# A change to a kernel

A Trainium2 kernel in raw Bass. Each change is traced through the code before it is run; then its result is given, and at the end why.

## The inputs

From the reference program:

~~~python
kernel_name = 'mk_adj_preln_d2_adj_r2_4e5a16'
_drawn_inputs = setup_inputs
def setup_inputs(seed: int=0):
    np.random.seed(seed)
    _w = jnp.asarray
    def _rec_inputs():
        import jax
        import jax.numpy as jnp
        _gk = jax.random.key(seed)
        x = -0.000929 + 1 * jax.random.normal(jax.random.fold_in(_gk, 1), (8192, 128), jnp.float32)
        _w = (1.0 + jnp.arange(8192, dtype=jnp.float32)) ** (-0.5)
        _w = _w / _w.mean()
        _pij = jnp.clip(0.000488281 * _w[:, None] * _w[None, :], 0.0, 1.0)
        _a = jax.random.uniform(jax.random.fold_in(_gk, 2), (8192, 8192)) < _pij
        _a = jnp.logical_or(_a, jnp.eye(8192, dtype=bool))
        _af = _a.astype(jnp.float32)
        _af = _af * jax.random.uniform(jax.random.fold_in(_gk, 3), (8192, 8192), jnp.float32, 0.05, 1)
        adj = _af
        return (x, adj)
    x, adj = _rec_inputs()
    def _L0_gnn_setup():
        import jax, jax.numpy as jnp
        import numpy as np
        CUTOFF = 0.5
        key = jax.random.key(seed)
        k_z, k_d, k_w, k_mu, k_sg = jax.random.split(key, 5)
        N, D_IN, D_OUT = (4096, 128, 128)
        z = jax.random.normal(k_z, (N, D_IN), dtype=jnp.float32)
        dist_matrix = jax.random.uniform(k_d, (N, N), dtype=jnp.float32)
        W = jax.random.normal(k_w, (D_IN, D_OUT), dtype=jnp.float32)
        B = jnp.zeros((D_OUT,), dtype=jnp.float32)
        mu = jax.random.normal(k_mu, (1,), dtype=jnp.float32)
        sigma = jax.random.normal(k_sg, (1,), dtype=jnp.float32)
        return {'z': z, 'dist_matrix': dist_matrix, 'W': W, 'B': B, 'mu': mu, 'sigma': sigma}
    _L0_gnn_all = _L0_gnn_setup()
    _L0_gnn_in = {k: v for k, v in _L0_gnn_all.items() if k in ('W', 'B', 'mu', 'sigma')}
    del _L0_gnn_all
    def _L1_gnn_setup():
        import jax, jax.numpy as jnp
        import numpy as np
        N = 4096
        C_IN = 128
        C_OUT = 128
        key = jax.random.key(seed)
        k1, k2, k3, k4 = jax.random.split(key, 4)
        x = jax.random.normal(k1, (N, C_IN), dtype=jnp.float32)
        adj = jax.random.uniform(k2, (N, N), dtype=jnp.float32)
        mask = jax.random.uniform(k3, (N, N), dtype=jnp.float32)
        W = jax.random.normal(k4, (C_OUT, C_IN), dtype=jnp.float32) * (1.0 / np.sqrt(C_IN))
        return {'x': x, 'adj': adj, 'mask': mask, 'W': W}
    _L1_gnn_all = _L1_gnn_setup()
    _L1_gnn_in = {k: v for k, v in _L1_gnn_all.items() if k in ('W',)}
    del _L1_gnn_all
    return {'x': x, 'adj': adj, 'L0_gnn_W': _L0_gnn_in['W'], 'L0_gnn_B': _L0_gnn_in['B'], 'L0_gnn_mu': _L0_gnn_in['mu'], 'L0_gnn_sigma': _L0_gnn_in['sigma'], 'L1_gnn_W': _L1_gnn_in['W']}
def setup_inputs(seed=0):
    import zlib
    import numpy as np
    out = dict(_drawn_inputs(seed))
    spreads = {'L0_gnn_B': (0.0, 0.8)}
    factors = {'L0_gnn_W': 7.581}
    for name, (base, spread) in spreads.items():
        noise = np.random.default_rng([zlib.crc32(name.encode()), seed]).standard_normal(out[name].shape)
        drawn = base * np.exp(spread * noise) if base else spread * noise
        out[name] = jnp.asarray(drawn.astype(out[name].dtype))
    for name, factor in factors.items():
        out[name] = (out[name] * factor).astype(out[name].dtype)
    return out
~~~

## The kernel

This version passes the check below.

~~~python
from contextlib import ExitStack
import concourse.bass as bass
from concourse import mybir
ALU = mybir.AluOpType
ACT = mybir.ActivationFunctionType
F32 = mybir.dt.float32
P = 128
D = 128
N = 8192
CHUNK = 512
NC = N // CHUNK
G = CHUNK // P
TILE = G * CHUNK
A_RING = 5
S_RING = 7
Q_RING = 3
XA_RING = 4
LN_EPS = 1e-5
CUTOFF = 0.5
TINY = 2.0 ** -60
QUOTA = [0, 4, 7, 9] + [12] * 12
S_STEPS = NC * NC
H2_STEP = 9
class Chain:
    def __init__(self, index, row, sources, final):
        self.index, self.row, self.sources, self.final = index, row, sources, final
class Item:
    def __init__(self, row, source, chain, step):
        self.row, self.source, self.chain, self.step = row, source, chain, step
        self.own = chain is None
def best_row(c, limit, done):
    found = None
    for row in range(NC):
        left = [J for J in range(limit) if (row, J) not in done]
        if row in (c - 1, c) or not left:
            continue
        key = (row < c, len(left), -row if row < c else row)
        if found is None or key > found[0]:
            found = key, row, left
    return found
def merged(a, b):
    out, n = [], len(a) + len(b)
    ia = 0
    for k in range(n):
        if (ia < len(a) and ia * n <= k * len(a)) or k - ia >= len(b):
            out.append(a[ia])
            ia += 1
        else:
            out.append(b[k - ia])
    return out
def make_plan():
    done, chains, items, order = set(), [], [], []
    for c in range(NC):
        own = [J for J in range(c) if (c, J) not in done][-QUOTA[c]:] if QUOTA[c] else []
        need = QUOTA[c] - len(own)
        late = []
        while need > 0:
            found = best_row(c, 1 if c == 1 else c - 1, done)
            if found is None:
                break
            _, row, left = found
            chain = Chain(len(chains), row, left[:need], False)
            chains.append(chain)
            late += [(row, J, chain) for J in chain.sources]
            need -= len(chain.sources)
            done.update((row, J) for J in chain.sources)
        done.update((c, J) for J in own)
        picked = merged([(c, J, None) for J in own[:-1]], late)
        if own:
            picked.append((c, own[-1], None))
        if c == 1:
            picked = picked[-1:] + picked[:-1]
            places = [H2_STEP + 2 * k for k in range(len(picked))]
        else:
            places = [(2 * k + 1) * NC // (2 * len(picked)) for k in range(len(picked))]
        at = dict(zip(places, picked))
        rest = iter(J for J in range(NC) if J not in own)
        order.append([at[i][1] if i in at and at[i][2] is None else next(rest) for i in range(NC)])
        items += [Item(row, J, chain, c * NC + i) for i, (row, J, chain) in sorted(at.items())]
    ends = []
    for row in range(NC):
        chain = Chain(len(chains), row, [J for J in range(NC) if (row, J) not in done], True)
        chains.append(chain)
        ends.append(chain)
    tail = [(ch, J) for ch in ends[:2] for J in ch.sources[:-1]]
    tail += [(ch, ch.sources[-1]) for ch in ends[:2]]
    tail += [(ch, J) for ch in ends[2:] for J in ch.sources]
    items += [Item(ch.row, J, ch, S_STEPS + k) for k, (ch, J) in enumerate(tail)]
    return chains, items, order
CHAINS, ITEMS, ORDER = make_plan()
STEPS = S_STEPS + len([it for it in ITEMS if it.step >= S_STEPS])
AT_STEP = [[] for _ in range(STEPS + 8)]
for m, it in enumerate(ITEMS):
    it.m = m
    AT_STEP[it.step].append(it)
LOADS = []
S_LOAD = [None] * S_STEPS
for s in range(STEPS):
    if s < S_STEPS:
        S_LOAD[s] = len(LOADS)
        LOADS.append((s, None))
    for it in AT_STEP[s]:
        if it.own:
            it.load = S_LOAD[s]
            LOADS[it.load] = (s, it)
        else:
            it.load = len(LOADS)
            LOADS.append((None, it))
Q_COUNT = {"dve": 0, "act": 0}
for it in ITEMS:
    if it.step >= S_STEPS:
        it.by = "act" if it.m % 2 else "dve"
    else:
        it.by = "act" if it.m % 4 == 3 and it.row != it.source else "dve"
    if it.row == it.source:
        it.by = "dve"
    Q_COUNT[it.by] += 1
    it.squares = Q_COUNT[it.by]
for it in ITEMS:
    peers = [x for x in ITEMS if x.chain is it.chain and x.row == it.row]
    it.first, it.last = it is peers[0], it is peers[-1]
OWN_LAST = {it.row: it.m for it in ITEMS if it.own and it.last}
for ch in CHAINS:
    mine = [it for it in ITEMS if it.chain is ch]
    ch.begin, ch.end, ch.last_m = mine[0].step, mine[-1].step, mine[-1].m
    ch.before = [x for x in CHAINS[:ch.index] if x.row == ch.row]
EVENTS = sorted([(ch.end + 2, 1, ch.row, ch) for ch in CHAINS if not ch.final]
                + [(NC * (c + 1) + 4, 0, c, None) for c in range(NC)], key=lambda e: e[:3])
STORES = {}
for n, (_, _, row, ch) in enumerate(EVENTS):
    STORES.setdefault(row, []).append((n, ch))
def state_before(ch):
    found = None
    for n, other in STORES[ch.row]:
        if other is ch:
            break
        if ch.final or n < [k for k, o in STORES[ch.row] if o is ch][0]:
            found = n
    return found
def prior_of(c):
    mine = [n for n, ch in STORES[c]]
    k = [ch for n, ch in STORES[c]].index(None)
    return mine[k - 1] if k else None
EVENT_INDEX = {(row, None if ch is None else ch.index): n for n, (_, _, row, ch) in enumerate(EVENTS)}
PRIORS = [c for c in range(NC) if prior_of(c) is not None]
def gnn_program(nc, xT, adjT, W0, B0, mu, sigma, W1T, outT):
    with ExitStack() as ctx:
        def sb(name, shape):
            return ctx.enter_context(nc.sbuf_tensor(name, shape, F32))
        def bank(name):
            return ctx.enter_context(nc.psum_tensor(name, [P, CHUNK], F32))
        def sem(name):
            return ctx.enter_context(nc.semaphore(name))
        acc_dram = nc.dram_tensor("acc_dram", [D, N], F32).ap()
        h1 = sb("h1", [P, NC * G, D])
        h2 = sb("h2", [P, NC * G, D])
        rings = sb("rings", [P, (A_RING + Q_RING + S_RING) * TILE])
        a_ring, q_ring, s_ring = 0, A_RING, A_RING + Q_RING
        x_buf = [sb(f"x_buf{n}", [D, CHUNK]) for n in range(2)]
        xa_buf = [sb(f"xa_buf{n}", [D, CHUNK]) for n in range(XA_RING)]
        square_buf = [sb("square_buf", [D, CHUNK]), xa_buf[0]]
        normed_buf = [sb("normed_buf", [D, CHUNK]), xa_buf[1]]
        rstd_buf = sb("rstd_buf", [D, CHUNK])
        y_buf = sb("y_buf", [D, CHUNK])
        rstd_columns = sb("rstd_columns", [P, NC * G])
        bias_rows = sb("bias_rows", [P, D])
        w0 = sb("w0", [D, D])
        w1 = sb("w1", [D, D])
        centre_w = sb("centre_w", [D, D])
        mean_of = sb("mean_of", [D, D])
        eye = sb("eye", [P, P])
        small = sb("small", [P, 16])
        mu_c, sigma_c, inv_mu, neg_2c, var2, inv_var2, neg_k, c_sq, exp_bias, tiny_c, eps_c = (
            small[:, n:n + 1] for n in range(11))
        p_l1 = [bank("p_l1a"), bank("p_l1b")]
        p_own = [bank("p_own0"), bank("p_own1")]
        p_x = [bank("p_x0"), bank("p_x1")]
        p_stat = bank("p_stat")
        p_proj = bank("p_proj")
        p_node_stat = [p_stat, p_x[0], p_x[1], p_own[1]]
        p_node_proj = [p_proj, p_own[0]]
        a_loaded = [sem(f"a_loaded{n}") for n in range(A_RING)]
        x_loaded = [sem("x_loaded0"), sem("x_loaded1")]
        weights_loaded = sem("weights_loaded")
        params_loaded = sem("params_loaded")
        param_step = sem("param_step")
        eye_zeroed = sem("eye_zeroed")
        eye_ready = sem("eye_ready")
        diag_marked = sem("diag_marked")
        premasked = sem("premasked")
        ln_done = sem("ln_done")
        recip_done = sem("recip_done")
        squared = sem("squared")
        sens_done = sem("sens_done")
        s_used = sem("s_used")
        q_plain = sem("q_plain")
        q_by = {"dve": sem("q_by_dve"), "act": sem("q_by_act")}
        q_used = sem("q_used")
        node_centred = sem("node_centred")
        node_squared = sem("node_squared")
        node_var = sem("node_var")
        node_log = sem("node_log")
        node_rstd = sem("node_rstd")
        node_relu = sem("node_relu")
        node_projected = sem("node_projected")
        h1_ready = sem("h1_ready")
        x1_added = sem("x1_added")
        row_centred = sem("row_centred")
        row_squared = sem("row_squared")
        row_var = sem("row_var")
        row_log = sem("row_log")
        row_rstd = sem("row_rstd")
        row_normed = sem("row_normed")
        row_projected = sem("row_projected")
        h2_ready = sem("h2_ready")
        prior_added = sem("prior_added")
        y_ready = sem("y_ready")
        y_stored = sem("y_stored")
        prior_loaded = sem("prior_loaded")
        xa_loaded = [sem(f"xa_loaded{n}") for n in range(XA_RING)]
        xa_added = sem("xa_added")
        xa_stored = [sem(f"xa_stored{n}") for n in range(XA_RING)]
        def tile(ring, slot):
            return rings[:, (ring + slot) * TILE:(ring + slot + 1) * TILE]
        def block_of(ring, slot, g):
            start = (ring + slot) * TILE + g * CHUNK
            return rings[:, start:start + CHUNK]
        def diagonal(ring, slot):
            start = (ring + slot) * TILE
            v = rings[:, start:start + G * (CHUNK + P)]
            return v.rearrange("p (g n) -> p g n", g=G)[:, :, 0:P]
        def columns(dram, c):
            return dram[:, c * CHUNK:(c + 1) * CHUNK]
        def a_rounds(load):
            return 16 * (load // A_RING + 1)
        block = ctx.enter_context(nc.Block())
        @block.sync
        def _(sp):
            def load_tile(n):
                if n >= A_RING:
                    s, it = LOADS[n - A_RING]
                    if s is not None:
                        sp.wait_ge(premasked, s + 1)
                    if it is not None:
                        sp.wait_ge(q_by[it.by], it.squares)
                s, it = LOADS[n]
                row, J = (s // NC, ORDER[s // NC][s % NC]) if s is not None else (it.row, it.source)
                sp.dma_start(tile(a_ring, n % A_RING), adjT[row * NC + J, :, :]).then_inc(
                    a_loaded[n % A_RING], 16)
            def load_nodes(n):
                if n >= 2:
                    sp.wait_ge(node_centred, n - 1)
                sp.dma_start(x_buf[n % 2][:, :], columns(xT, n)).then_inc(x_loaded[n % 2], 16)
            def load_residual(c):
                if c < 2:
                    sp.wait_ge(node_centred, NC)
                else:
                    sp.wait_ge(row_centred, c - 1)
                if c == 2:
                    sp.wait_ge(y_stored, 16)
                if c > 2:
                    sp.wait_ge(y_ready, c - 2)
                sp.dma_start(x_buf[c % 2][:, :], columns(xT, c)).then_inc(x_loaded[c % 2], 16)
            def store_y(c):
                if c == 0:
                    sp.wait_ge(x1_added, 1)
                else:
                    sp.wait_ge(y_ready, c)
                sp.dma_start(columns(acc_dram, c), (x_buf[0] if c == 0 else y_buf)[:, :]).then_inc(
                    y_stored, 16)
            def wait_state(n):
                _, _, row, ch = EVENTS[n]
                if ch is None:
                    sp.wait_ge(y_stored, 16 * (row + 1))
                else:
                    sp.wait_ge(xa_stored[ch.index % XA_RING], 16 * (ch.index // XA_RING + 1))
            def load_prior(c):
                if c > 1:
                    sp.wait_ge(y_stored, 16 * c)
                wait_state(prior_of(c))
                sp.dma_start(y_buf[:, :], columns(acc_dram, c)).then_inc(prior_loaded, 16)
            def load_state(ch):
                if state_before(ch) is None:
                    return
                k = ch.index
                if k >= XA_RING:
                    sp.wait_ge(xa_stored[k % XA_RING], 16 * (k // XA_RING))
                wait_state(state_before(ch))
                sp.dma_start(xa_buf[k % XA_RING][:, :], columns(acc_dram, ch.row)).then_inc(
                    xa_loaded[k % XA_RING], 16)
            def store_chain(ch):
                sp.wait_ge(xa_added, ch.index + 1)
                sp.dma_start(columns(outT if ch.final else acc_dram, ch.row),
                             xa_buf[ch.index % XA_RING][:, :]).then_inc(xa_stored[ch.index % XA_RING], 16)
            load_tile(0)
            load_nodes(0)
            load_tile(1)
            load_nodes(1)
            sp.dma_start(mu_c, mu.partition_broadcast(P)).then_inc(params_loaded, 16)
            sp.dma_start(sigma_c, sigma.partition_broadcast(P)).then_inc(params_loaded, 16)
            sp.dma_start(w0[:, :], W0).then_inc(weights_loaded, 16)
            sp.dma_start(w1[:, :], W1T).then_inc(weights_loaded, 16)
            sp.dma_start(bias_rows[:, :], B0.partition_broadcast(P)).then_inc(weights_loaded, 16)
            n = 2
            for s in range(STEPS + 8):
                c, i = divmod(s, NC)
                for ch in CHAINS:
                    if s == ch.end + (3 if ch.final else 5):
                        store_chain(ch)
                if c >= 1 and i == 8 and c <= NC:
                    store_y(c - 1)
                if s == NC + 1:
                    load_residual(0)
                if i == 9 and 1 <= c < NC:
                    load_residual(c)
                if i == 10 and c in PRIORS:
                    load_prior(c)
                for ch in CHAINS:
                    if s == (ch.begin if ch.final else ch.end + 1):
                        load_state(ch)
                if s >= STEPS:
                    continue
                last = max([S_LOAD[s]] if s < S_STEPS else [], default=0)
                last = max([last] + [it.load for it in AT_STEP[s]])
                while n <= last:
                    load_tile(n)
                    n += 1
                if 2 <= s < NC:
                    load_nodes(s)
        @block.tensor
        def _(pe):
            def l1(t):
                c, i = divmod(t, NC)
                J = ORDER[c][i]
                if c == 0:
                    pe.wait_ge(h1_ready, J + 1)
                if i == 0 and c >= 2:
                    pe.wait_ge(x1_added, c - 1)
                pe.wait_ge(sens_done, t + 1)
                for g in range(G):
                    last = pe.matmul(p_l1[c % 2][:, :], h1[:, J * G + g, :], block_of(s_ring, t % S_RING, g),
                                     start=(i == 0 and g == 0), stop=(i == NC - 1 and g == G - 1))
                last.then_inc(s_used, 1)
            def l2(it):
                if it.first and it.own:
                    if it.row >= 3:
                        pe.wait_ge(y_ready, it.row - 2)
                elif it.first and it.chain.index >= 2:
                    pe.wait_ge(xa_added, it.chain.index - 1)
                pe.wait_ge(h2_ready, it.source + 1)
                pe.wait_ge(q_by[it.by], it.squares)
                out = p_own[it.row % 2] if it.own else p_x[it.chain.index % 2]
                for g in range(G):
                    last = pe.matmul(out[:, :], h2[:, it.source * G + g, :], block_of(q_ring, it.m % Q_RING, g),
                                     start=(it.first and g == 0), stop=(it.last and g == G - 1))
                last.then_inc(q_used, 1)
            def centre_nodes(n):
                pe.wait_ge(x_loaded[n % 2], 16 * (n // 2 + 1))
                if n >= 4:
                    pe.wait_ge(node_rstd, n - 3)
                pe.matmul(p_node_stat[n % 4][:, :], centre_w[:, :], x_buf[n % 2][:, :], start=True,
                          stop=True).then_inc(node_centred, 1)
            def node_variances(n):
                pe.wait_ge(node_squared, n + 1)
                for g in range(G):
                    last = pe.matmul(p_node_stat[n % 4][:, g:g + 1],
                                     square_buf[n % 2][:, g * P:(g + 1) * P], mean_of[:, 0:1],
                                     start=True, stop=True)
                last.then_inc(node_var, 1)
            def project_nodes(n):
                pe.wait_ge(node_relu, n + 1)
                if n == 0:
                    pe.wait_ge(weights_loaded, 48)
                if n >= 2:
                    pe.wait_ge(h1_ready, n - 1)
                for g in range(G):
                    last = pe.matmul(p_node_proj[n % 2][:, g * P:(g + 1) * P],
                                     normed_buf[n % 2][:, g * P:(g + 1) * P], w0[:, :],
                                     start=True, stop=True)
                last.then_inc(node_projected, 1)
            def centre_row(c):
                pe.wait_ge(x1_added, c + 1)
                if c >= 1:
                    pe.wait_ge(row_normed, c)
                pe.matmul(p_stat[:, :], centre_w[:, :], x_buf[c % 2][:, :], start=True,
                          stop=True).then_inc(row_centred, 1)
            def variance_row(c):
                pe.wait_ge(row_squared, c + 1)
                if c >= 1:
                    pe.wait_ge(h2_ready, c)
                pe.matmul(p_proj[:, :], mean_of[:, :], square_buf[0][:, :], start=True,
                          stop=True).then_inc(row_var, 1)
            def project_row(c):
                pe.wait_ge(row_normed, c + 1)
                for g in range(G):
                    last = pe.matmul(p_proj[:, g * P:(g + 1) * P],
                                     normed_buf[0][:, g * P:(g + 1) * P], w1[:, :],
                                     start=True, stop=True)
                last.then_inc(row_projected, 1)
            pe.wait_ge(param_step, 4)
            centre_nodes(0)
            for s in range(NC):
                if s + 1 < NC:
                    centre_nodes(s + 1)
                if s >= 2:
                    project_nodes(s - 2)
                if s >= 4:
                    l1(s - 4)
                node_variances(s)
            project_nodes(NC - 2)
            l1(NC - 4)
            project_nodes(NC - 1)
            for t in range(NC - 3, NC):
                l1(t)
            for s in range(NC + 3, STEPS + 8):
                c, i = divmod(s, NC)
                if i == 4 and c <= NC:
                    centre_row(c - 1)
                if i == 8 and c < NC or s == S_STEPS + 7:
                    project_row(c - 1)
                if s - 3 < S_STEPS:
                    l1(s - 3)
                if i == 6 and c <= NC:
                    variance_row(c - 1)
                if s - 1 < STEPS:
                    for it in AT_STEP[s - 1]:
                        l2(it)
        @block.vector
        def _(dve):
            steps = [0]
            def small_step(instruction):
                steps[0] += 1
                instruction.then_inc(param_step, 1)
                dve.wait_ge(param_step, steps[0])
            dve.memset(eye[:, :], 0.0).then_inc(eye_zeroed, 1)
            small_step(dve.memset(tiny_c, TINY))
            small_step(dve.memset(mean_of[:, :], 1.0 / D))
            small_step(dve.memset(eps_c, LN_EPS))
            dve.wait_ge(eye_ready, 1)
            small_step(dve.tensor_tensor(centre_w[:, :], eye[:, :], mean_of[:, :], ALU.subtract))
            def constants():
                dve.wait_ge(params_loaded, 32)
                small_step(dve.reciprocal(inv_mu, mu_c))
                small_step(dve.tensor_scalar(neg_2c, inv_mu, -2.0, None, ALU.mult))
                small_step(dve.tensor_tensor(var2, sigma_c, sigma_c, ALU.mult))
                small_step(dve.tensor_scalar(var2, var2, 2.0, None, ALU.mult))
                small_step(dve.reciprocal(inv_var2, var2))
                small_step(dve.tensor_scalar(neg_k, inv_var2, -1.0, None, ALU.mult))
                small_step(dve.tensor_tensor(c_sq, inv_mu, inv_mu, ALU.mult))
                small_step(dve.tensor_tensor(exp_bias, c_sq, neg_k, ALU.mult))
            marks = [0]
            def add_eye(ring, slot):
                d = diagonal(ring, slot)
                return dve.tensor_tensor(d, d, eye[:, :].unsqueeze(1).to_broadcast([P, G, P]), ALU.add)
            def premask(t):
                c, i = divmod(t, NC)
                load = S_LOAD[t]
                slot = load % A_RING
                dve.wait_ge(a_loaded[slot], a_rounds(load))
                if ORDER[c][i] == c:
                    add_eye(a_ring, slot).then_inc(diag_marked, 1)
                    marks[0] += 1
                    dve.wait_ge(diag_marked, marks[0])
                if t >= S_RING:
                    dve.wait_ge(s_used, t - S_RING + 1)
                dve.scalar_tensor_tensor(out=tile(s_ring, t % S_RING), in0=tile(a_ring, slot), scalar=CUTOFF,
                                         in1=tile(a_ring, slot), op0=ALU.is_lt,
                                         op1=ALU.mult).then_inc(premasked, 1)
            def square(t):
                dve.wait_ge(recip_done, t + 1)
                v = tile(s_ring, t % S_RING)
                dve.scalar_tensor_tensor(out=v, in0=v, scalar=neg_2c, in1=v, op0=ALU.add,
                                         op1=ALU.mult).then_inc(squared, 1)
            plain = [0]
            def square_adj(it):
                slot = it.load % A_RING
                dve.wait_ge(a_loaded[slot], a_rounds(it.load))
                if it.m >= Q_RING:
                    dve.wait_ge(q_used, it.m - Q_RING + 1)
                a = tile(a_ring, slot)
                squares = dve.tensor_tensor(tile(q_ring, it.m % Q_RING), a, a, ALU.mult)
                if it.row == it.source:
                    squares.then_inc(q_plain, 1)
                    plain[0] += 1
                    dve.wait_ge(q_plain, plain[0])
                    squares = add_eye(q_ring, it.m % Q_RING)
                squares.then_inc(q_by["dve"], 1)
            def relu_nodes(n):
                dve.wait_ge(node_centred, n + 1)
                if n >= 2:
                    dve.wait_ge(node_projected, n - 1)
                dve.tensor_scalar(normed_buf[n % 2][:, :], p_node_stat[n % 4][:, :], 0.0, None,
                                  ALU.max).then_inc(node_relu, 1)
            def keep_h1(n):
                dve.wait_ge(node_projected, n + 1)
                dve.wait_ge(node_rstd, n + 1)
                if n == 0:
                    dve.wait_ge(weights_loaded, 48)
                for g in range(G):
                    block_n = n * G + g
                    last = dve.scalar_tensor_tensor(
                        out=h1[:, block_n, :], in0=p_node_proj[n % 2][:, g * P:(g + 1) * P],
                        scalar=rstd_columns[:, block_n:block_n + 1], in1=bias_rows[:, :],
                        op0=ALU.mult, op1=ALU.add)
                last.then_inc(h1_ready, 1)
            def add_x1(c):
                dve.wait_ge(s_used, (c + 1) * NC)
                dve.wait_ge(x_loaded[c % 2], 16 * (NC // 2 + c // 2 + 1))
                dve.tensor_tensor(x_buf[c % 2][:, :], p_l1[c % 2][:, :], x_buf[c % 2][:, :],
                                  ALU.add).then_inc(x1_added, 1)
            def norm_row(c):
                dve.wait_ge(row_rstd, c + 1)
                if c >= 1:
                    dve.wait_ge(row_projected, c)
                dve.scalar_tensor_tensor(out=normed_buf[0][:, :], in0=p_stat[:, :], scalar=0.0,
                                         in1=rstd_buf[:, :], op0=ALU.max,
                                         op1=ALU.mult).then_inc(row_normed, 1)
            def add_y(c):
                dve.wait_ge(x1_added, c + 1)
                if c in PRIORS:
                    dve.wait_ge(prior_loaded, 16 * (PRIORS.index(c) + 1))
                    dve.tensor_tensor(y_buf[:, :], y_buf[:, :], x_buf[c % 2][:, :],
                                      ALU.add).then_inc(prior_added, 1)
                    dve.wait_ge(prior_added, PRIORS.index(c) + 1)
                elif c >= 2:
                    dve.wait_ge(y_stored, 16 * c)
                dve.wait_ge(q_used, OWN_LAST[c] + 1)
                dve.tensor_tensor(y_buf[:, :], p_own[c % 2][:, :],
                                  (y_buf if c in PRIORS else x_buf[c % 2])[:, :],
                                  ALU.add).then_inc(y_ready, 1)
            def add_chain(ch):
                k = ch.index
                buf = xa_buf[k % XA_RING]
                dve.wait_ge(q_used, ch.last_m + 1)
                if state_before(ch) is None:
                    if k >= XA_RING:
                        dve.wait_ge(xa_stored[k % XA_RING], 16 * (k // XA_RING))
                    dve.tensor_copy(buf[:, :], p_x[k % 2][:, :]).then_inc(xa_added, 1)
                else:
                    loads = len([o for o in CHAINS[:k + 1]
                                 if o.index % XA_RING == k % XA_RING and state_before(o) is not None])
                    dve.wait_ge(xa_loaded[k % XA_RING], 16 * loads)
                    dve.tensor_tensor(buf[:, :], p_x[k % 2][:, :], buf[:, :], ALU.add).then_inc(xa_added, 1)
            for s in range(STEPS + 8):
                c, i = divmod(s, NC)
                if 2 <= s < S_STEPS + 2:
                    square(s - 2)
                if s < S_STEPS:
                    premask(s)
                for it in AT_STEP[s]:
                    if it.by == "dve":
                        square_adj(it)
                if 3 <= s < NC + 3:
                    keep_h1(s - 3)
                if s < NC:
                    relu_nodes(s)
                    if s == 1:
                        constants()
                if c >= 1 and c <= NC:
                    if i == 3:
                        add_x1(c - 1)
                    if i == 4 and c >= 2:
                        add_y(c - 1)
                    if i == 7:
                        norm_row(c - 1)
                for ch in CHAINS:
                    if s == ch.end + 2:
                        add_chain(ch)
        @block.scalar
        def _(act):
            act.preload_act_table_set("natural_log_exp_and_others")
            act.wait_ge(param_step, 3)
            def log(t):
                act.wait_ge(premasked, t + 1)
                v = tile(s_ring, t % S_RING)
                act.activation(v, v, ACT.Ln, bias=tiny_c).then_inc(ln_done, 1)
            def reciprocal(t):
                act.wait_ge(ln_done, t + 1)
                v = tile(s_ring, t % S_RING)
                act.activation(v, v, ACT.Exp, scale=-1.0).then_inc(recip_done, 1)
            def sensitivity(t):
                act.wait_ge(squared, t + 1)
                v = tile(s_ring, t % S_RING)
                act.activation(v, v, ACT.Exp, bias=exp_bias, scale=neg_k).then_inc(sens_done, 1)
            def square_adj(it):
                slot = it.load % A_RING
                act.wait_ge(a_loaded[slot], a_rounds(it.load))
                if it.m >= Q_RING:
                    act.wait_ge(q_used, it.m - Q_RING + 1)
                act.activation(tile(q_ring, it.m % Q_RING), tile(a_ring, slot),
                               ACT.Square).then_inc(q_by["act"], 1)
            def square_nodes(n):
                act.wait_ge(node_relu, n + 1)
                if n >= 2:
                    act.wait_ge(node_var, n - 1)
                act.activation(square_buf[n % 2][:, :], p_node_stat[n % 4][:, :],
                               ACT.Square).then_inc(node_squared, 1)
            def rstd_nodes(n):
                v = rstd_columns[:, n * G:(n + 1) * G]
                act.wait_ge(node_var, n + 1)
                act.activation(v, p_node_stat[n % 4][:, 0:G], ACT.Ln, bias=eps_c).then_inc(node_log, 1)
                act.wait_ge(node_log, n + 1)
                act.activation(v, v, ACT.Exp, scale=-0.5).then_inc(node_rstd, 1)
            def square_row(c):
                act.wait_ge(row_centred, c + 1)
                if c >= 1:
                    act.wait_ge(row_var, c)
                act.activation(square_buf[0][:, :], p_stat[:, :], ACT.Square).then_inc(row_squared, 1)
            def rstd_row(c):
                act.wait_ge(row_var, c + 1)
                if c >= 1:
                    act.wait_ge(row_normed, c)
                act.activation(rstd_buf[:, :], p_proj[:, :], ACT.Ln, bias=eps_c).then_inc(row_log, 1)
                act.wait_ge(row_log, c + 1)
                act.activation(rstd_buf[:, :], rstd_buf[:, :], ACT.Exp, scale=-0.5).then_inc(row_rstd, 1)
            def keep_h2(c):
                act.wait_ge(row_projected, c + 1)
                act.activation(h2[:, c * G:(c + 1) * G, :], p_proj[:, :].rearrange("p (g n) -> p g n", g=G),
                               ACT.Copy).then_inc(h2_ready, 1)
            for s in range(STEPS + 8):
                c, i = divmod(s, NC)
                if 1 <= s < S_STEPS + 1:
                    reciprocal(s - 1)
                if s == 2:
                    act.wait_ge(param_step, 12)
                if 2 <= s < S_STEPS + 2:
                    sensitivity(s - 2)
                if s < S_STEPS:
                    log(s)
                for it in AT_STEP[s]:
                    if it.by == "act":
                        square_adj(it)
                if s < NC:
                    square_nodes(s)
                if 1 <= s < NC + 1:
                    rstd_nodes(s - 1)
                if 1 <= c <= NC:
                    if i == 5:
                        square_row(c - 1)
                    if i == 6:
                        rstd_row(c - 1)
                    if i == 8 and c < NC or s == S_STEPS + 7:
                        keep_h2(c - 1)
            for k in range(XA_RING):
                act.wait_ge(xa_stored[k], 16 * len(CHAINS[k::XA_RING]))
        @block.gpsimd
        def _(pool):
            pool.wait_ge(eye_zeroed, 1)
            pool.affine_select(out=eye[:, :], in_=eye[:, :], compare_op=ALU.not_equal, fill=1.0, base=0,
                               pattern=[[-1, P]], channel_multiplier=1).then_inc(eye_ready, 1)
def kernel(x, adj, L0_gnn_W, L0_gnn_B, L0_gnn_mu, L0_gnn_sigma, L1_gnn_W):
    import numpy as np
    import concourse.bacc as bacc
    from concourse.bass_utils import run_bass_kernel_spmd
    tiles = np.asarray(adj).reshape(NC, CHUNK, NC, G, P).transpose(0, 2, 4, 3, 1)
    arrays = {
        "xT": np.ascontiguousarray(np.asarray(x).T),
        "adjT": np.ascontiguousarray(tiles).reshape(NC * NC, P, TILE),
        "W0": np.ascontiguousarray(L0_gnn_W),
        "B0": np.ascontiguousarray(L0_gnn_B),
        "mu": np.ascontiguousarray(L0_gnn_mu),
        "sigma": np.ascontiguousarray(L0_gnn_sigma),
        "W1T": np.ascontiguousarray(np.asarray(L1_gnn_W).T),
    }
    nc = bacc.Bacc("TRN2", target_bir_lowering=False, num_devices=1)
    args = [nc.dram_tensor(name, a.shape, mybir.dt.from_np(a.dtype), kind="ExternalInput").ap()
            for name, a in arrays.items()]
    outT = nc.dram_tensor("outT", (D, N), F32, kind="ExternalOutput").ap()
    gnn_program(nc, *args, outT)
    r = run_bass_kernel_spmd(nc, [arrays], core_ids=[0])
    return np.ascontiguousarray(r.results[0]["outT"].T)
~~~

## The check

Each version is built for the chip and then run in the instruction-level simulator with its race detector on. The run must end, and the outputs must be finite and agree with the reference within bounds. A version can fail by a data race, a semaphore race, a deadlock, NaN or inf, wrong values, a read of memory that it has not written, or a refusal by the build. The simulator fills memory that was never written with NaN and refuses most reads of bytes that still belong to an earlier tile. The race detector takes semaphore waits and drains, with what follows from them, as order. Queue order serves between TensorE's matmuls and transposes, except in the row-tile case below; on another engine it does not order a compute instruction's write after an earlier compute instruction's read, whatever the distance. It also counts as data races, when nothing orders them, two engines on one PSUM bank and 32-partition quadrant, reads included; two matmuls from different row tiles of one tiling mode into one bank and quadrant; and two Pool instructions in which different Q7 cores both read or both write the same 16 partitions, the cores being counted from each operand's start partition. A wait on an engine's compute instruction covers its earlier compute instructions. Most reads of SBUF or PSUM bytes last written under another tensor's name are refused, padding included.

## Change 1, to the kernel above

~~~diff
--- before.py
+++ after.py
@@ -18,77 +18,81 @@
 LN_EPS = 1e-5
 CUTOFF = 0.5
 TINY = 2.0 ** -60
-QUOTA = [0, 4, 7, 9] + [12] * 12
+QUOTA = [0, 5, 9, 11] + [12] * 11
 S_STEPS = NC * NC
 H2_STEP = 9
+TAIL = 7
+EVAC = 3
+STEAL = 0.5
 class Chain:
-    def __init__(self, index, row, sources, final):
-        self.index, self.row, self.sources, self.final = index, row, sources, final
+    def __init__(self, row, sources, final):
+        self.row, self.sources, self.final = row, sources, final
 class Item:
     def __init__(self, row, source, chain, step):
         self.row, self.source, self.chain, self.step = row, source, chain, step
         self.own = chain is None
-def best_row(c, limit, done):
+def slots_of(c):
+    if c == 1:
+        n = QUOTA[1]
+        return [H2_STEP + k * (NC - H2_STEP) // n for k in range(n)]
+    if c < NC - 1:
+        n = QUOTA[c]
+        return [(2 * k + 1) * NC // (2 * n) for k in range(n)]
+    n = NC * NC - NC - sum(QUOTA) - TAIL
+    return [(2 * k + 1) * NC // (2 * n) for k in range(n)] + [NC + k for k in range(TAIL)]
+def next_chain(c, places, done):
     found = None
+    late = places[0] >= H2_STEP
+    limit = c if late else c - 1
     for row in range(NC):
+        if row == c or row == c - 1 and not late:
+            continue
         left = [J for J in range(limit) if (row, J) not in done]
-        if row in (c - 1, c) or not left:
+        if not left:
             continue
-        key = (row < c, len(left), -row if row < c else row)
+        key = -(STEAL * (row > c) + 1 / len(left)), -row if row < c else row
         if found is None or key > found[0]:
             found = key, row, left
     return found
-def merged(a, b):
-    out, n = [], len(a) + len(b)
-    ia = 0
-    for k in range(n):
-        if (ia < len(a) and ia * n <= k * len(a)) or k - ia >= len(b):
-            out.append(a[ia])
-            ia += 1
-        else:
-            out.append(b[k - ia])
-    return out
 def make_plan():
-    done, chains, items, order = set(), [], [], []
-    for c in range(NC):
-        own = [J for J in range(c) if (c, J) not in done][-QUOTA[c]:] if QUOTA[c] else []
-        need = QUOTA[c] - len(own)
-        late = []
-        while need > 0:
-            found = best_row(c, 1 if c == 1 else c - 1, done)
-            if found is None:
-                break
-            _, row, left = found
-            chain = Chain(len(chains), row, left[:need], False)
+    done, chains, items, order = set(), [], [], [list(range(NC))]
+    for c in range(1, NC):
+        places = slots_of(c)
+        own = [J for J in range(c) if (c, J) not in done][-len(places):]
+        steps = sorted({i for i in places if i < NC})
+        own_at = {steps[(2 * k + 1) * len(steps) // (2 * len(own))]: J for k, J in enumerate(own)}
+        own_at.pop(max(own_at))
+        own_at[NC - 1 if NC - 1 in steps else steps[-1]] = own[-1]
+        done.update((c, J) for J in own)
+        free, picked, taken = [], [], set()
+        for i in places:
+            if i in own_at and i not in taken:
+                taken.add(i)
+                picked.append((i, c, own_at[i], None))
+            else:
+                free.append(i)
+        while free:
+            _, row, left = next_chain(c, free, done)
+            left = left[:len(free)]
+            chain = Chain(row, left, False)
             chains.append(chain)
-            late += [(row, J, chain) for J in chain.sources]
-            need -= len(chain.sources)
-            done.update((row, J) for J in chain.sources)
-        done.update((c, J) for J in own)
-        picked = merged([(c, J, None) for J in own[:-1]], late)
-        if own:
-            picked.append((c, own[-1], None))
-        if c == 1:
-            picked = picked[-1:] + picked[:-1]
-            places = [H2_STEP + 2 * k for k in range(len(picked))]
-        else:
-            places = [(2 * k + 1) * NC // (2 * len(picked)) for k in range(len(picked))]
-        at = dict(zip(places, picked))
+            done.update((row, J) for J in left)
+            picked += [(i, row, J, chain) for i, J in zip(free, left)]
+            free = free[len(left):]
         rest = iter(J for J in range(NC) if J not in own)
-        order.append([at[i][1] if i in at and at[i][2] is None else next(rest) for i in range(NC)])
-        items += [Item(row, J, chain, c * NC + i) for i, (row, J, chain) in sorted(at.items())]
-    ends = []
-    for row in range(NC):
-        chain = Chain(len(chains), row, [J for J in range(NC) if (row, J) not in done], True)
-        chains.append(chain)
-        ends.append(chain)
-    tail = [(ch, J) for ch in ends[:2] for J in ch.sources[:-1]]
-    tail += [(ch, ch.sources[-1]) for ch in ends[:2]]
-    tail += [(ch, J) for ch in ends[2:] for J in ch.sources]
-    items += [Item(ch.row, J, ch, S_STEPS + k) for k, (ch, J) in enumerate(tail)]
+        order.append([own_at[i] if i in own_at else next(rest) for i in range(NC)])
+        picked.sort(key=lambda p: p[0])
+        items += [Item(row, J, chain, c * NC + i) for i, row, J, chain in picked]
+    ends = [Chain(row, [J for J in range(NC) if (row, J) not in done], True) for row in range(NC)]
+    ends.sort(key=lambda ch: -len(ch.sources))
+    chains += ends
+    tail = [(ch, J) for ch in ends for J in ch.sources]
+    items += [Item(ch.row, J, ch, S_STEPS + TAIL + k) for k, (ch, J) in enumerate(tail)]
+    for k, ch in enumerate(chains):
+        ch.index = k
     return chains, items, order
 CHAINS, ITEMS, ORDER = make_plan()
-STEPS = S_STEPS + len([it for it in ITEMS if it.step >= S_STEPS])
+STEPS = ITEMS[-1].step + 1
 AT_STEP = [[] for _ in range(STEPS + 8)]
 for m, it in enumerate(ITEMS):
     it.m = m
@@ -108,7 +112,7 @@
             LOADS.append((None, it))
 Q_COUNT = {"dve": 0, "act": 0}
 for it in ITEMS:
-    if it.step >= S_STEPS:
+    if it.step >= S_STEPS - NC:
         it.by = "act" if it.m % 2 else "dve"
     else:
         it.by = "act" if it.m % 4 == 3 and it.row != it.source else "dve"
@@ -122,7 +126,7 @@
 OWN_LAST = {it.row: it.m for it in ITEMS if it.own and it.last}
 for ch in CHAINS:
     mine = [it for it in ITEMS if it.chain is ch]
-    ch.begin, ch.end, ch.last_m = mine[0].step, mine[-1].step, mine[-1].m
+    ch.begin, ch.end, ch.first_m, ch.last_m = mine[0].step, mine[-1].step, mine[0].m, mine[-1].m
     ch.before = [x for x in CHAINS[:ch.index] if x.row == ch.row]
 EVENTS = sorted([(ch.end + 2, 1, ch.row, ch) for ch in CHAINS if not ch.final]
                 + [(NC * (c + 1) + 4, 0, c, None) for c in range(NC)], key=lambda e: e[:3])
@@ -143,6 +147,20 @@
     return mine[k - 1] if k else None
 EVENT_INDEX = {(row, None if ch is None else ch.index): n for n, (_, _, row, ch) in enumerate(EVENTS)}
 PRIORS = [c for c in range(NC) if prior_of(c) is not None]
+EVAC_AFTER, STORE_AFTER, LOAD_AFTER = {}, {}, {}
+for ch in CHAINS:
+    ch.evac = ch.last_m + (1 if ch.final else EVAC)
+    ch.store = ch.evac + A_RING
+    EVAC_AFTER.setdefault(min(ch.evac, len(ITEMS) - 1), []).append(ch)
+    STORE_AFTER.setdefault(min(ch.store, len(ITEMS) - 1), []).append(ch)
+    if state_before(ch) is not None:
+        free = CHAINS[ch.index - XA_RING].store if ch.index >= XA_RING else 0
+        free = max([free, ch.first_m] + [o.store for o in ch.before])
+        own = [it.m for it in ITEMS if it.step >= (ch.row + 1) * NC + 9]
+        if ch.begin >= (ch.row + 1) * NC:
+            free = max(free, own[0])
+        assert free <= ch.evac + A_RING - 1, (ch.row, ch.sources, free, ch.evac)
+        LOAD_AFTER.setdefault(free, []).append(ch)
 def gnn_program(nc, xT, adjT, W0, B0, mu, sigma, W1T, outT):
     with ExitStack() as ctx:
         def sb(name, shape):
@@ -302,29 +320,27 @@
             sp.dma_start(w1[:, :], W1T).then_inc(weights_loaded, 16)
             sp.dma_start(bias_rows[:, :], B0.partition_broadcast(P)).then_inc(weights_loaded, 16)
             n = 2
-            for s in range(STEPS + 8):
+            for s in range(STEPS):
                 c, i = divmod(s, NC)
-                for ch in CHAINS:
-                    if s == ch.end + (3 if ch.final else 5):
-                        store_chain(ch)
                 if c >= 1 and i == 8 and c <= NC:
                     store_y(c - 1)
                 if s == NC + 1:
                     load_residual(0)
                 if i == 9 and 1 <= c < NC:
                     load_residual(c)
-                if i == 10 and c in PRIORS:
+                if i == 13 and c in PRIORS:
                     load_prior(c)
-                for ch in CHAINS:
-                    if s == (ch.begin if ch.final else ch.end + 1):
+                if s < S_STEPS and S_LOAD[s] >= n:
+                    load_tile(S_LOAD[s])
+                    n = S_LOAD[s] + 1
+                for it in AT_STEP[s]:
+                    if it.load >= n:
+                        load_tile(it.load)
+                        n = it.load + 1
+                    for ch in STORE_AFTER.get(it.m, []):
+                        store_chain(ch)
+                    for ch in LOAD_AFTER.get(it.m, []):
                         load_state(ch)
-                if s >= STEPS:
-                    continue
-                last = max([S_LOAD[s]] if s < S_STEPS else [], default=0)
-                last = max([last] + [it.load for it in AT_STEP[s]])
-                while n <= last:
-                    load_tile(n)
-                    n += 1
                 if 2 <= s < NC:
                     load_nodes(s)
         @block.tensor
@@ -550,6 +566,8 @@
                 for it in AT_STEP[s]:
                     if it.by == "dve":
                         square_adj(it)
+                    for ch in EVAC_AFTER.get(it.m, []):
+                        add_chain(ch)
                 if 3 <= s < NC + 3:
                     keep_h1(s - 3)
                 if s < NC:
@@ -563,9 +581,6 @@
                         add_y(c - 1)
                     if i == 7:
                         norm_row(c - 1)
-                for ch in CHAINS:
-                    if s == ch.end + 2:
-                        add_chain(ch)
         @block.scalar
         def _(act):
             act.preload_act_table_set("natural_log_exp_and_others")
~~~

### Trace

1. Hunks in order.
 - QUOTA becomes `[0, 5, 9, 11] + [12] * 11` (15 entries); TAIL, EVAC, STEAL are added.
 - `Chain` loses its index; `slots_of` and `next_chain` replace `best_row` and `merged`. `make_plan` is rewritten, sets `ch.index` at the end, and allows four or five items in one step (row 15).
 - `by` alternates from `S_STEPS - NC`. `first_m`, EVAC_AFTER, STORE_AFTER and LOAD_AFTER are keyed by item number, with an assert.
 - sync: the loop is `range(STEPS)`; stores and loads follow items; `load_prior` moves to i == 13.
 - vector: `add_chain` moves into the item loop.

2. Slot counts. The quotas sum to 0+5+9+11+132 = 157. For c = 15, n = 256-16-157-7 = 76, so 76 places (2k+1)*16//152 lie in steps 0..15 and 7 more at 16..22. Non-final items total 157+76+7 = 240. That leaves 16 for `ends`, provided every row keeps a source. Source 15 is outside `limit` (at most 15, so J ≤ 14) and outside every own list (J < c). So each of the 16 rows keeps exactly source 15, and each final chain has one item. Final items have steps 256+7+k, k = 0..15, so 263..278 and STEPS = 279. `S_LOAD[s]` is guarded by s < S_STEPS in both places.

3. Does `next_chain` always find a row? At c = 1 the places are 9+k*7//5 = 9,10,11,13,14. own = [0]; steps[5//2] = 11 gives {11:0}, popped, then 15 is not a step, so own_at[14] = 0. Four places are free; late holds and limit = 1, so rows 0 and 2.. offer source 0. Keys: row > c scores -(0.5+1), row 0 scores -1, so row 0 first, then rows 15, 14, 13 (key uses the larger row). At c = 2, n = 9: 0,2,4,6,8,9,11,13,15; own [0,1] at steps[9//4=2] = 4 and steps[27//4=6] = 11, the latter moved to 15. Limit is 1 for places[0] = 0, and rows 0 and 1 are excluded or done, so seven chains of source 0 are needed from rows 3..12, of which ten remain. As `free` shrinks to ≥ 9, limit 2 opens rows 0 and 1 with source 1. It closes. At c = 15, 240-157 = 83 items remain by arithmetic; but early frees have limit 14, leaving source 14 rows until late; late begins at step 9 of 15. It closes.

4. Order of `h2` readiness. An item in step s of row c < H2_STEP uses sources ≤ c-2; a chain starting at places[0] ≥ 9 uses up to c-1. `project_row(c-1)` is at i = 8, and `l2` runs one step later, so ready. An own item at early steps with J = c-1: own[-1] is J = c-1, moved to step 15. The other own sources are ≤ c-2, needing h2 from row c-1's i = 8. For the tail steps 256..262, sources ≤ 14: ready. Final source 15 needs `h2_ready` 16, from `project_row` at s == S_STEPS+7 = 263. Its `l2` is issued at s = 264. On act, `keep_h2` also runs at s = 263. Good.

5. Do own_at collisions arise? own_at maps index (2k+1)*L//(2*len(own)) into distinct steps if len(own) ≤ L. For c = 15, L = 16 and own ≤ 15. Popping max and setting 15 is safe. For c = 14, 12 places at 0,2,3,4,6,7,8,10,11,12,14,15, own ≤ 12. ORDER takes own J at those steps, the rest in order; counts match 16 as own has no duplicates. If own were empty, `max(own_at)` would raise; source c-1 of row c cannot be done earlier because limit ≤ c-1, so own is nonempty.

6. Shared loads: an own item has `it.load = S_LOAD[s]`. In row 15 about five items share a step; one own per step via `taken`. Loads of a step are S first, then items in order, and sync issues in that sequence. Initially n = 2: S_LOAD[0] = 0, S_LOAD[1] = 1; steps 2 onward have no items before 16+9. Good. `load_tile(n)` waits premasked/q_by for load n-5. At a row-15 step with five items: S, i1..i5, i1 sharing the load of S; the next S waits for i1. Vector order: square, premask, then items. Loads preceding are always earlier in order.

7. Does the row-15 density break PSUM order? `l2` waits `xa_added` index-1 for a bank `p_x[k%2]`. Chains are interleaved only with own items if each chain occupies consecutive free places. So chain k+2 starts after chain k+1 ends. Its first `l2` needs add_chain(k), emitted by vector after item last_m(k)+3. Vector's add_chain(k) at item e+3 (after that item's own square) waits `q_used` ≥ last_m+1. Is there a cycle with Q_RING 3? Suppose chains k, k+1, k+2 have one item each: k at m, k+1 at m+1, k+2 at m+2. `l2(m+2)` waits add_chain(k), after square m+3 on vector (if DVE). Square m+3 waits `q_used` ≥ m+1: l2(m) done, not m+2. add_chain(k) then proceeds after item m+3. So no cycle through the ring directly.

8. Does add_chain order hold by index? `xa_added` counts in order; EVAC_AFTER appends by CHAINS order and evac is increasing with last_m. A chain is created in order of free places, so last_m increases. The final chains use evac = last_m+1; the last non-final has last_m 239, evac 242. Final chain 0 has last_m 240, evac 241, earlier than 242. Question: does the vector run add_chain(final 0) after item 241 before add_chain(last non-final) after 242?

9. Item numbering: non-final items are m = 0..239, final m = 240..255. Item 239 sits at step 262, the last of the places. Is it in a chain? Own items of row 15 lie at steps ≤ 15, so the 7 tail places are free ones and item 239 belongs to the last non-final chain L. evac(L) = 242; evac(final F0, index L+1) = 241; evac(F1) = 242. EVAC_AFTER[241] = [F0] and EVAC_AFTER[242] = [L, F1]. So vector runs add(F0) before add(L). The third-last chain could also be displaced: if the one before L ends at 238, its evac is 241 and is listed first in [.., F0].

10. Consequence for correctness. `xa_added` is a counter: sync's `store_chain(L)` waits `xa_added ≥ L+1`; ch.store(L) = 247, store(F0) = 246. Vector increments once for F0 (making the count L+1) and once for L (L+2). `store_chain(F0)` waits L+2, met after both. `store_chain(L)` waits L+1, issued later on sync after F0's wait of L+2, so both adds are done. Thus stores are still covered by queue order of waits.

11. PE side: `l2(F1)`, index L+2, first, waits `xa_added ≥ L+1`, meant for chain L's bank. Count L+1 comes from F0's add, executed first, so F1's matmul at m = 241 with start=True would write p_x[L%2] before add(L) reads it. Does anything else order it? add(F0) waits `q_used ≥ 241`, so F0's matmul is done; the vector next runs square 242 if DVE (m even: `by` is dve), which waits q_used ≥ 240, then add(L), which waits `q_used ≥ 240`. PE on F1 needs xa_added L+1, h2, and q_by for 241 (act). After add(F0), both proceed unordered. F1 in p_x[L%2] overwrites L's sum, or collides with its read.

12. Could F0 be ordered by a state load that stalls? add(F0) waits `xa_loaded` for its state. load_state(F0) is in LOAD_AFTER at free ≥ max of before-stores. If F0's row is L's row, free would be store(L) = 247 > evac+4 = 245 and the assert would fail; more generally, the assert 
free ≤ evac+4 must hold for all. Check F0: free includes CHAINS[index-4].store = last_m+8 of a chain three before L. With last_m ≤ 236, free ≤ 244 ≤ 245. `ends.sort` is stable and all lengths are 1, so F0 is row 0, F1 row 1, F2 row 2. F0 loaded after item 244 would still be waited on by vector at item 241: load_state at sync after load_tile(244's), which needs only a-slot reuse of load 239's item. Sync's 5-deep lead makes that pass.

13. Is L's row possibly ≥ 5? Last picks: among rows left, key -1/len favours long remainders; ties favour the larger -row, the smallest row under 15. The one-item chains of source 14 that end the list come in ascending rows, so L would be about row 14. Its final chain F14 has last_m 254 and free ≥ 247: fine. The final rows 0.. ascend alike, so the assert looks satisfied. Seven or more one-item chains end the list, so L-1 ends at 238 and evac 241, giving [L-1, F0] at 241, [L, F1] at 242.

14. Recheck the count for F1: adds in order …, L-1 (count L), F0 (count L+1), L, F1. `l2(F1)` waits `xa_added ≥ L+1`: met by F0. And `l2(F0)` waits ≥ L, met by L-1, correct. At the same point the vector's add(L) still waits only for `q_used` and its own `xa_loaded`; it reads p_x[L%2], the bank F1 writes. No wait separates F1's write from L's read. Also add(F1) after it would read mixed data. The bank conflict is unordered.

15. Remaining places. `load_prior` at i = 13 waits store conditions already issued. Stores min-clamped to item 255 stay in index order. The act end wait covers `xa_stored`. Operands are unchanged. The row-15 `add_x1(15)` at s = 259 and `add_y` at s = 260 still lie inside STEPS.

16. Weighing: the only fault found is the inverted evacuation at the switch from EVAC = 3 to 1, where `xa_added` counts F0 for L. PE (F1 matmul) and VectorE (add of L) meet on one PSUM bank with nothing ordering them. The detector should report a data race before any value comparison. A build assert or a deadlock earlier is the lesser possibility.

Verdict before the run: it fails with a data race (chance of passing: 14 in 100).

### Result

The version deadlocked.

~~~text
DeadlockException: Deadlock detected!
simulate(): machine quiescent with 10 timeline(s) still parked — deadlock:
  Core 0: PE waits for DVE, DVE waits for PE.
  Core 0: PE is stuck at I-4184 (EventSemaphore, just before kernel.py:401): x1_added (Sem131) is 14 and must be >= 15. DVE I-6916 (TensorTensor, kernel.py:525) would add 1, but comes 2 instructions after I-6913, where DVE is stuck; 1 more instruction would add to it.
  Core 0: DVE is stuck at I-6913 (TensorTensor, kernel.py:497): q_used (Sem122) is 171 and must be >= 172. PE I-4196 (Matmult, kernel.py:370) would add 1, but comes 10 instructions after I-4184, where PE is stuck; 84 more instructions would add to it.
  Core 0: PL is stuck at I-9349 (EventSemaphore, just after kernel.py:664): barrier_Pool_Activation_PE_DVE_SP_gather (Sem96) is 0 and must be >= 4. ACT I-9340 (Drain) would add 1, but comes 125 instructions after I-9121, where ACT is stuck; 3 more instructions would add to it.
  Core 0: ACT is stuck at I-9121 (Activation, kernel.py:605): q_used (Sem122) is 171 and must be >= 173. PE I-4196 (Matmult, kernel.py:370) would add 1, but comes 10 instructions after I-4184, w
~~~

## Trying a fix

PE's `x1_added` 15 is `centre_row(14)` at step 244; DVE's `q_used` 172 is item 174's square at step 243, and ACT's 173 belongs to item 175; its last line is cut. Step 243 holds items 171 to 175. Their squares precede `add_x1(14)` and, beyond Q_RING = 3, need `l2(171)`, which PE queues behind `centre_row(14)`. The 76-item row in `slots_of` closes the cycle. PE must run `l2` first, which also covers `variance_row` and `project_row`.

Two later slips: `evac` inverts at item 241, as steps 9 to 14 found. Stores clamped to item 255 precede the load of the chain ending at 253, whose add they await, and loads keyed 256 and 257 never run. So `evac` must not fall, and sync must drain unclamped keys in order.

~~~diff
--- before.py
+++ after.py
@@ -150,8 +150,8 @@
 EVAC_AFTER, STORE_AFTER, LOAD_AFTER = {}, {}, {}
 for ch in CHAINS:
-    ch.evac = ch.last_m + (1 if ch.final else EVAC)
+    ch.evac = max([ch.last_m + (1 if ch.final else EVAC)] + list(EVAC_AFTER))
     ch.store = ch.evac + A_RING
     EVAC_AFTER.setdefault(min(ch.evac, len(ITEMS) - 1), []).append(ch)
-    STORE_AFTER.setdefault(min(ch.store, len(ITEMS) - 1), []).append(ch)
+    STORE_AFTER.setdefault(ch.store, []).append(ch)
     if state_before(ch) is not None:
         free = CHAINS[ch.index - XA_RING].store if ch.index >= XA_RING else 0
@@ -344,4 +344,9 @@
                 if 2 <= s < NC:
                     load_nodes(s)
+            for m in range(len(ITEMS), CHAINS[-1].store + 1):
+                for ch in STORE_AFTER.get(m, []):
+                    store_chain(ch)
+                for ch in LOAD_AFTER.get(m, []):
+                    load_state(ch)
         @block.tensor
         def _(pe):
@@ -431,4 +436,7 @@
             for s in range(NC + 3, STEPS + 8):
                 c, i = divmod(s, NC)
+                if s - 1 < STEPS:
+                    for it in AT_STEP[s - 1]:
+                        l2(it)
                 if i == 4 and c <= NC:
                     centre_row(c - 1)
@@ -439,7 +447,4 @@
                 if i == 6 and c <= NC:
                     variance_row(c - 1)
-                if s - 1 < STEPS:
-                    for it in AT_STEP[s - 1]:
-                        l2(it)
         @block.vector
         def _(dve):
~~~

With `l2` first, PE frees the Q slots of step 243 before it waits for `add_x1(14)`. Row work still precedes its consumers, and `h2_ready` for source 14 or 15 is signalled before use. Evacuations now follow chain index. Sync runs keys 256 to 261 after the loop, so each late load follows only the store that frees its buffer. The remaining risk is an unseen cycle between `xa_loaded` and the A ring in the dense row, or a race the deadlock hid; a pass is more likely than not. Chance of passing: 77 in 100.

The patched version passed the check.

The run confirms that the four mends together pass the check; none was tested alone, and the patched version was not run on a chip. It cures the fault. PE loses the freedom to run `centre_row`, `l1` and the other row work ahead of the previous step's `l2`, in all rows. By the printed order, moving the row work before the items on DVE would also break the cycle. "also covers `variance_row`" mends no cycle: item 183 needs only `l2(180)`. "follows only the store" is false: earlier stores precede too.

## Why change 1 failed

The rule, from code and message: each engine here goes no further than an unmet wait, so a consumer may not stand behind work whose producer comes after the items that need that consumer. The passing kernel had the same order, but `dict(zip(places, picked))` gave it at most one item per step. The Trainium skill's hang-debugging page names unsatisfiable waits as a cause of hangs, so a chip would hang too.

The trace in hindsight. Step 7 read the wait rightly ("Square m+3 waits `q_used` ≥ m+1: l2(m) done") but stopped at "no cycle through the ring directly". That holds among `l2`, the squares and `add_chain` alone; it left out the row work and so assumed that PE reaches `l2(m)` freely. Step 2 had the 76 places; the five items of one step had to be put against the ring, with the row work on each engine. Of the row steps on DVE, step 15 looked only at `add_x1(15)` and the `add_y` after it.

A second cycle of this kind waited in step 247: square 194 needs item 191, whose `l2` stood behind `project_row(14)` on PE, and `norm_row(14)`, for which that waits, came after the items (not run). Moving `l2` forward removes it as well.

Step 13's "F14 ... fine" is false too: its load has key 256, past the last item. Step 15's remark that the clamped stores stay in index order is true, but it missed the loads.

Step 3's seven source-0 chains are also wrong: only four free places of row 2 precede step 9.

Step 14's "add(F1) after it would read mixed data" is false: F1's first matmul has `start=True` and its add waits for `q_used` 242, so that add reads F1's own sum. Only the add of L is at risk.

The inversion of steps 9 to 14 stands in the printed lines (not run, since the deadlock comes first). The patched version lacks it: `max` with the keys of `EVAC_AFTER` keeps `evac` from falling.

To carry over. When a change puts more items in one step than their ring has slots, list for each engine what precedes and follows those items, and check that neither a consumer of these items nor any work queued before it on its engine waits on something that another engine does only after the items that need that consumer. Check also that every key of a schedule table is visited by the loop that reads it.
